# A change to a kernel

A Trainium2 kernel in raw Bass. Each change is traced through the code before it is run; then its result is given, and at the end why.

## The inputs

From the reference program:

~~~python
kernel_name = 'mk_flamingo_gated_d2_seqx_r8_10b4d6'
~~~

The reference program's inputs, by name, type and shape:

~~~text
x: float32 [4, 256, 256]
ctx_1024: float32 [4, 1601, 128]
mask_BxS2_bf1: bool [4, 1601]
g_xattn: float32 [2]
g_ffn: float32 [2]
L0_xattn_Wq: float32 [256, 256]
L0_xattn_bq: float32 [256]
L0_xattn_Wk: float32 [128, 256]
L0_xattn_bk: float32 [256]
L0_xattn_Wv: float32 [128, 256]
L0_xattn_bv: float32 [256]
L0_xattn_Wkv_dca: float32 [128, 512]
L0_xattn_bkv_dca: float32 [512]
L0_xattn_qn_w: float32 [16]
L0_xattn_qn_b: float32 [16]
L0_xattn_kn_w: float32 [16]
L0_xattn_kn_b: float32 [16]
L0_xattn_kn_dca_w: float32 [16]
L0_xattn_kn_dca_b: float32 [16]
L0_xattn_Wo: float32 [256, 256]
L0_xattn_bo: float32 [256]
L0_ffn_sw1: float32 [128, 256]
L0_ffn_swg: float32 [128, 256]
L0_ffn_sw2: float32 [256, 128]
L0_ffn_rw1: float32 [16, 128, 64]
L0_ffn_rwg: float32 [16, 128, 64]
L0_ffn_rw2: float32 [16, 64, 128]
L0_ffn_Wg: float32 [16, 256]
L0_ffn_Wdown: float32 [64, 256]
L0_ffn_Wup: float32 [256, 64]
L0_ffn_biases: float32 [16]
L1_xattn_Wq: float32 [256, 2048]
L1_xattn_Wk: float32 [128, 1024]
L1_xattn_Wv: float32 [128, 1024]
L1_xattn_Wo: float32 [2048, 256]
L1_ffn_W_up: float32 [1024, 256]
L1_ffn_W_gate: float32 [1024, 256]
L1_ffn_W_down: float32 [256, 1024]
~~~

## The kernel

This version passes the check below. Parts that the changes do not touch are left out, as marked.

~~~python
from contextlib import ExitStack
import concourse.bass as bass
from concourse import mybir
F32 = mybir.dt.float32
BF16 = mybir.dt.bfloat16
U8 = mybir.dt.uint8
ALU = mybir.AluOpType
ACT = mybir.ActivationFunctionType
AX = mybir.AxisListType
B, S, D, KD = 4, 256, 256, 128
PR0 = [1, 1, 1, 2]
FOLD0 = 4
WST = 2
LEAD = 17
S2, NDCA = 1601, 16
NMAIN = S2 - NDCA
NKT = 13
TAIL = S2 - 12 * 128
TMAIN = NMAIN - 12 * 128
H = 16
NT = B * S // 128
E = 16
SCALE1 = 1.0 / float(128.0 ** 0.5)
NEG = 1e30
INS = ["x", "ctxT", "ctxk", "mrow", "mcol", "mtail", "gates", "wk0", "wv0", "wo0", "bo0", "prm",
       "sw1T", "swgT", "sw2T", "rw1T", "rwgT", "rw2T", "WgT", "WdT", "WuT", "bias_e",
       "wqT1", "wkT1", "wvT1", "wo1", "wup", "wgate", "wdown", "ident", "seld", "rsel"]
class Lane:
    def __init__(self, eng, sem):
        self.eng, self.sem, self.n, self.seen = eng, sem, 0, {}
    def wait(self, *after):
        for t in after:
            if t is None:
                continue
            if isinstance(t, list):
                self.wait(*t)
                continue
            sem, v = t
            if self.seen.get(id(sem), 0) < v:
                self.seen[id(sem)] = v
                self.eng.wait_ge(sem, v)
    def do(self, f, *after, sig=True):
        self.wait(*after)
        ins = f()
        if not sig:
            return None
        self.n += 1
        ins.then_inc(self.sem, 1)
        return (self.sem, self.n)
    def last(self):
        return (self.sem, self.n) if self.n else None
def program(nc, a, out):
    root = ExitStack()
    with root:
        def sem(name):
            return root.enter_context(nc.semaphore(name))
        engines = (("pe", nc.tensor), ("dve", nc.vector), ("act", nc.scalar), ("pool", nc.gpsimd), ("sp", nc.sync))
        pe, dve, act, pool, sp = (Lane(e, sem("s_" + n)) for n, e in engines)
        V, T, A, G = nc.vector, nc.tensor, nc.scalar, nc.gpsimd
        nd = [0]
        arena = root.enter_context(nc.sbuf_tensor("arena", [128, 207 * 256], F32))
        class Region:
            def __init__(self, lo, hi=207 * 1024):
                self.at, self.hi = lo, hi
        keep = Region(0)
        def sb(name, shape, dt=F32, region=keep):
            n = 1
            for v in shape[1:]:
                n *= v
            size = (n * {F32: 4, BF16: 2, U8: 1}[dt] + 63) // 64 * 64
            lo = region.at
            region.at += size
            assert region.at <= region.hi, (name, region.at, region.hi)
            t_ = arena[0:shape[0], lo // 4:(lo + size) // 4]
            if dt != F32:
                t_ = t_.bitcast(dt)
            t_ = t_[:, 0:n]
            if len(shape) > 2:
                ax = "abcde"[:len(shape) - 1]
                t_ = t_.rearrange(f"p ({' '.join(ax)}) -> p {' '.join(ax)}", **dict(zip(ax, shape[1:])))
            return t_
        def load(dst, src, *after, lane=None):
            nd[0] += 1
            s = sem(f"d{nd[0]}")
            lane = lane or sp
            lane.wait(*after)
            eng = nc.sync if lane is sp else nc.gpsimd
            eng.dma_start(dst, src).then_inc(s, 16)
            return (s, 16)
        class Counted:
            def __init__(self, name):
                self.s, self.n = sem(name), 0
            def start(self, dst, src, *after):
                sp.wait(*after)
                self.n += 16
                nc.sync.dma_start(dst, src).then_inc(self.s, 16)
                return (self.s, self.n)
        def mm(out_, lhsT, rhs, *after, start=True, stop=True, sig=True):
            return pe.do(lambda: T.matmul(out_, lhsT, rhs, start=start, stop=stop, skip_group_check=True),
                         *after, sig=sig)
        def tp(out_, in_, idn, *after, sig=True):
            return pe.do(lambda: T.transpose(out_, in_, idn), *after, sig=sig)
        def barrier():
            ts = [l.last() for l in (pe, dve, act, pool)]
            for l in (pe, dve, act, pool, sp):
                l.wait(ts)
        BK = [root.enter_context(nc.psum_tensor(f"BK{i}", [128, 512], F32)) for i in range(8)]
        BANKS = [b_[:, :] for b_ in BK]
        MB = [BK[4], BK[5]]
        MI = BK[7]
        MBf = [None, None]
        x_sb = sb("x_sb", [128, NT, D])
        idn = sb("idn", [128, 128])
# ... lines 114 to 125 left out
        def ln_batch(b, hold, key, done):
            sl = slice(2 * b, 2 * b + 2)
            t = None
            for i in (2 * b, 2 * b + 1):
                t1 = dve.do(lambda: V.bn_stats(bns[:, i, :], x_sb[:, i, :]), x_tok[i], xnf[0])
                t = dve.do(lambda: V.bn_aggr(mv[:, i, :], bns[:, i, :]), t1)
            t = act.do(lambda: A.activation(rsq[:, sl], mv[:, sl, 1], ACT.Sqrt, bias=cst[:, 0:1]), t, t_c0)
            yield
            tr = dve.do(lambda: V.reciprocal(rst[:, sl], rsq[:, sl]), t)
            for k, i in enumerate((2 * b, 2 * b + 1)):
                t = dve.do(lambda: V.tensor_scalar(xn[:, k, :], x_sb[:, i, :], mv[:, i, 0:1], rst[:, i:i + 1],
                                                   ALU.subtract, ALU.mult), tr, xnf[0])
            yield
            for k in range(2):
                for c in range(2):
                    j = 2 * c + k
                    t1 = tp(BK[7][:, 128 * j:128 * j + 128], xn[:, k, 128 * c:128 * c + 128], idn[:, :], t, hold[key],
                            t_id, sig=(k + c == 2))
            xnf[0] = t1
            hold[key] = done[b] = act.do(lambda: A.copy(xnT[:, :, 256 * b:256 * b + 256],
                                                        BK[7][:, :].rearrange("p (c n) -> p c n", c=2)), t1)
            yield
        KB = 1024
# ... lines 149 to 164 left out
        Q = sb("Q", [128, 2, 8, 512], BF16, L0b)
# ... lines 166 to 173 left out
        NP = 6
# ... lines 175 to 180 left out
        on = sb("on", [128, 16, 16], F32, L0a)
# ... lines 182 to 202 left out
        for lo, hi in ((0, 2), (2, 7)):
            wk3 = wk[:, lo:hi, :].rearrange("p a (h d) -> p (a h) d", d=16)
            ws = wsum[:, 16 * lo:16 * hi]
            t = dve.do(lambda: V.tensor_reduce(ws, wk3, AX.X, ALU.add), t_wk)
            t_wkc.append(dve.do(lambda: V.scalar_tensor_tensor(
                out=wk3, in0=ws.unsqueeze(2).to_broadcast([128, 16 * (hi - lo), 16]), scalar=-1.0 / 16, in1=wk3,
                op0=ALU.mult, op1=ALU.add), t))
        t_rsb = act.do(lambda: A.copy(rsb[:, :, :, :].rearrange("p a b n -> p (a b) n"), rsf), t_rs)
        t_va = []
        for i in range(2):
            t_va.append(pool.do(lambda: G.memset(va[:, i, 0:12, :, 16:17], 1.0)))
            t = pool.do(lambda: G.memset(va[:, i, 12, :, :], 0.0))
            t_va.append(pool.do(lambda: G.memset(va[0:TMAIN, i, 12, :, 16:17], 1.0), t))
        t_q0 = pool.do(lambda: G.memset(Q[:, :, :, :], 0.0))
        t_ss = pool.do(lambda: G.memset(ss[:, :, :], 16.0))
        t_pv0 = dve.do(lambda: V.memset(BK[6][:, :], 0.0))
        t_vone = []
        for i in range(2):
            t_vone.append(dve.do(lambda: V.tensor_scalar(vd[0:TAIL, i, :, 16:17], va[0:TAIL, i, 0, :, 16:17],
                                                         prm[0:TAIL, 8:9], None, ALU.mult), t_va, t_prm))
        lnx = {}
        def grp(ap):
            return ap.rearrange("p (h d) -> p h d", d=16)
        fr = {"bank": {7: None}, "X": [None, None], "xi": 0, "bi": 0, "sq": [t_rsb, t_rsb], "si": 0, "kt": None, "qt": None,
              "kc": None, "kcq": None, "ss": t_ss, "kst": [None, None], "va": [None, None], "Q": [None, None],
              "ctx": [None, None], "PV": t_pv0}
        ktok, qtok, vtok, rowtok0 = {}, {}, {}, {}
        def prep(b, banks):
# ... lines 231 to 233 left out
            def bank():
                i = banks[fr["bi"] % len(banks)]
                fr["bi"] += 1
                return i, BK[i], fr["bank"].get(i)
            def stats(lo, hi, n, t):
                k = fr["si"] % 2
                fr["si"] += 1
                s4 = sq[0:n, 4 * k:4 * k + hi - lo, :]
                t1 = act.do(lambda: A.activation(s4, kc[0:n, lo:hi, :], ACT.Square), t, fr["sq"][k])
                yield
                if b == 0:
                    fr["sq"][k] = dve.do(lambda: V.tensor_reduce(
                        ss[0:n, lo:hi, :], s4.rearrange("p k (h d) -> p k h d", d=16), AX.X, ALU.add), t1, fr["ss"])
                    return fr["sq"][k]
                sv = s4.rearrange("p k (h d) -> p (k h) d", d=16)
                for w in (8, 4, 2):
                    t1 = pool.do(lambda: G.tensor_tensor(sv[:, :, 0:w], sv[:, :, 0:w], sv[:, :, w:2 * w], ALU.add), t1)
                fr["sq"][k] = pool.do(lambda: G.tensor_tensor(
                    ss[0:n, lo:hi, :].rearrange("p k h -> p (k h)").unsqueeze(2), sv[:, :, 0:1], sv[:, :, 1:2], ALU.add),
                    t1, fr["ss"])
                return fr["sq"][k]
            def queries():
                yield from ln_batch(b, fr["bank"], 7, lnx)
                for t2 in range(2):
                    i, bk, bf_ = bank()
                    tok = b * S + t2 * 128
                    mm(bk[:, 0:256], xnT[:, 0, tok:tok + 128], wk[:, 2, :], bf_, lnx[b], t_wkc[1], start=True, stop=False, sig=False)
                    t = mm(bk[:, 0:256], xnT[:, 1, tok:tok + 128], wk[:, 3, :], start=False, stop=True)
                    fr["bank"][i] = t = dve.do(lambda: V.tensor_tensor(kc[:, 14 + t2, :], bk[:, 0:256], wk[:, 6, :],
                                                                       ALU.add), t, fr["kcq"])
                    tq0.append(t)
                    yield
            st, tq0 = [], []
# ... lines 267 to 307 left out
            def scaled(lo, hi, n):
                v = kc[0:n, lo:hi, :].rearrange("p k (h d) -> p (k h) d", d=16)
                eng, ob = (pool, G) if b else (dve, V)
                return eng.do(lambda: ob.tensor_tensor(
                    v, v, ss[0:n, lo:hi, :].rearrange("p k h -> p (k h)").unsqueeze(2)
                    .to_broadcast([n, (hi - lo) * 16, 16]), ALU.mult), t_r)
# ... lines 314 to 317 left out
            def scale_out(bk, i, fill, n, wcol):
                k = fr["xi"] % 2
                fr["xi"] += 1
                fr["bank"][i] = tx = act.do(lambda: A.activation(
                    Xt[:, k, 0:n], bk, ACT.Identity, scale=prm[:, wcol:wcol + 1], bias=prm[:, wcol + 1:wcol + 2]), fill,
                    t_prm, fr["X"][k])
                return k, n, tx
            def split(x_, hi, lo, after):
                k, n, tx = x_
                th = dve.do(lambda: V.tensor_copy(hi, Xt[:, k, 0:n]), tx, after)
                eng, ob = (pool, G) if n > 100 and b else (dve, V)
                fr["X"][k] = eng.do(lambda: ob.tensor_tensor(lo, Xt[:, k, 0:n], hi, ALU.subtract), th)
                return fr["X"][k]
# ... lines 331 to 401 left out
        rowd = [nc.dram_tensor(f"rowd{i}", (16, 128), BF16, kind="Internal").ap() for i in range(2)]
# ... lines 403 to 493 left out
        def out0(b, qd, tpv):
            fr["PV"] = t = act.do(lambda: A.copy(oT[:, :], BK[6][:, :]), tpv, oTf[0])
            yield
            MI_ = BK[7]
# ... lines 498 to 532 left out
            yield
        def chain(*gens):
            for g in gens:
                if g is not None:
                    yield from g
# ... lines 538 to 579 left out
        def router_parts(l_rw):
            old = [pe.last(), act.last(), dve.last()]
            t_rh = pool.do(lambda: G.tensor_copy(rwh[:, :, :], rwf[:, :, :]), *l_rw, old)
            return t_rh, pool.do(lambda: G.tensor_tensor(rwl[:, :, :], rwf[:, :, :], rwh[:, :, :], ALU.subtract), t_rh)
        preps = {0: prep(0, [0, 1, 2, 3, 7])}
        def need(b, p):
            while (b, p) not in ktok:
                next(preps[b])
        LAG0 = 2
        NS0 = 16 * NKT
        mxs = chain(*[max0(g // 4, g % 4, need) for g in range(16)])
        og, nmx, ln0 = iter(()), [0], {}
        def maxima(half):
            while nmx[0] * 26 < (2 * (s_ + LEAD) + half) * 29:
                next(mxs, None)
                nmx[0] += 1
        for s_ in range(-LEAD, NS0 + LAG0):
            kt = s_ % 13
            b, qd = s_ // 52, (s_ // 13) % 4
            if s_ >= 0 and s_ < NS0:
                while (b, qd) not in rowtok0:
                    next(mxs)
                    nmx[0] += 1
                if kt == 0 and qd == 0:
                    for _ in preps[b]:
                        pass
                    if b == B - 1:
                        lf = moe_loads(fr["kst"][0], fr["ctx"][0])
# ... lines 608 to 611 left out
                for _ in range(PR0[s_ % 4]):
                    if b + 1 < B:
                        next(preps[b + 1], None)
            elif s_ < 0:
                next(preps[0], None)
                next(preps[0], None)
            maxima(1)
            if LAG0 <= s_:
                t = value0(s_ - LAG0, lambda: maxima(2))
                sv = s_ - LAG0
                if sv % 13 == 12:
                    for _ in og:
                        pass
                    bv, qv = sv // 52, (sv // 13) % 4
                    og = chain(out0(bv, qv, t), ln_batch(bv, fr["bank"], 7, ln0) if qv == 3 else None)
                    next(og)
                else:
                    next(og, None)
            maxima(2)
        for _ in og:
            pass
        barrier()
        l_w1, l_wd, l_wg, l_be, l_am, l_rw, l_sel, l_r2, l_w2, l_wu = lf
        bf = [None] * 8
        M1 = sb("M1", [128, 2, H, 128], F32, MN)
        N1 = sb("N1", [128, H, D], F32, MN)
        cth = sb("cth", [128, B, S2], BF16, CT)
        ctl = sb("ctl", [128, B, S2], BF16, CT)
        wq1 = sb("wq1", [128, H, D], F32, W1)
# ... lines 641 to 651 left out
        def fold(hs):
            for h in hs:
                for dt in range(2):
                    mm(BANKS[7][:, 128 * dt:128 * dt + 128], wq1[:, h, 128 * dt:128 * dt + 128], wk1[:, h // 2, :], l_wq,
                       l_wk, bf[7], sig=False)
                t = mm(BANKS[7][:, 256:512], wv1[:, h // 2, :], wo1[:, h, :], l_wv, l_wo)
                act.do(lambda: A.copy(M1[:, :, h, :], BANKS[7][:, 0:256].rearrange("p (c n) -> p c n", c=2)), t)
                bf[7] = act.do(lambda: A.copy(N1[:, h, :], BANKS[7][:, 256:512]))
                yield
        def context():
            t_ct = {}
            lc = {0: load(ctf[0], a["ctxT"][0])}
            for b in range(B):
                if b + 1 < B:
                    lc[b + 1] = load(ctf[(b + 1) % 2], a["ctxT"][b + 1], t_ct.get(b - 1), t_rl)
                for _ in range(4):
                    yield
                th = dve.do(lambda: V.tensor_copy(cth[:, b, :], ctf[b % 2]), lc[b])
                t_ct[b] = pool.do(lambda: G.tensor_tensor(ctl[:, b, :], ctf[b % 2], cth[:, b, :], ALU.subtract), th)
                yield
        t_sel = dve.do(lambda: V.tensor_copy(sel[:, :, :], seF[:, 0:E].unsqueeze(2).to_broadcast([128, E, 128])), l_sel)
        for i in range(NT):
            for c in range(2):
                t = mm(BANKS[6][:, 16 * i:16 * i + 16], xnT[:, c, 128 * i:128 * i + 128], wg_[:, c, :], l_wg, ln0[i // 2],
                       start=(c == 0), stop=(c == 1), sig=(c == 1 and i == NT - 1))
        lg = BANKS[6][:, 0:NT * E].rearrange("p (t e) -> p t e", e=E)
        tpr = act.do(lambda: A.activation(pr[:, :, :], lg, ACT.Sigmoid), t)
# ... lines 679 to 681 left out
        t = dve.do(lambda: V.tensor_tensor(pb[:, :, :], pr[:, :, :], be[:, :].unsqueeze(1).to_broadcast([128, NT, E]),
                                           ALU.add), tpr, l_be)
        side = fold(range(H))
        t8 = [dve.do(lambda: V.max(m8[:, i, :], pb[:, i, :]), t) for i in range(NT)]
        HX = {"rr": [None, None], "hh": [None] * 3}
        t_xl, t_hs, xlf = [None, None], [None, None], None
        for ch in range(2):
# ... lines 689 to 701 left out
            t_xl[ch] = xlf = dve.do(lambda: V.scalar_tensor_tensor(
                out=xl[:, ch, :], in0=xlH[:, :], scalar=amk[:, 9:10], in1=xlX[:, :], op0=ALU.mult, op1=ALU.add), t, l_am)
            bf[kb] = t1 = dve.do(lambda: V.tensor_tensor(tt_[:, ch, :], BANKS[kb], r2[:, ch, :], ALU.mult), tr, tm)
            t_hs[ch] = HX["rr"][ch] = pool.do(lambda: G.tensor_tensor(hsh[:, ch, :], tt_[:, ch, :], r2[:, ch, :],
                                                                      ALU.mult), t1, t_rl)
            if ch == 0:
                t9 = [dve.do(lambda: V.match_replace(pw[:, i, :], m8[:, i, :], pb[:, i, :], -3e38), t8[i])
                      for i in range(NT)]
                t = dve.do(lambda: V.tensor_tensor(pb[:, :, :], pb[:, :, :], pw[:, :, :], ALU.not_equal), t9[-1])
                t = dve.do(lambda: V.tensor_tensor(pr[:, :, :], pb[:, :, :], pr[:, :, :], ALU.mult), t)
                t = dve.do(lambda: V.tensor_reduce(sm[:, :], pr[:, :, :], AX.X, ALU.add), t)
                t = dve.do(lambda: V.reciprocal(smr[:, :], sm[:, :]), t)
                t_pw = dve.do(lambda: V.scalar_tensor_tensor(out=pw[:, :, :], in0=pr[:, :, :], scalar=2.5,
                                                             in1=smr[:, :].unsqueeze(2).to_broadcast([128, NT, E]),
                                                             op0=ALU.mult, op1=ALU.mult), t)
        for _ in range(FOLD0):
            next(side)
        t1 = dve.do(lambda: V.tensor_copy(hb[:, 0, :, :], pw[:, :, :]), t_pw)
        t = dve.do(lambda: V.tensor_copy(pw3[:, :, 0, :], hb[:, 0, :, :]), t1)
        t = dve.do(lambda: V.tensor_tensor(pw[:, :, :], pw[:, :, :], pw3[:, :, 0, :], ALU.subtract), t)
        t = dve.do(lambda: V.tensor_copy(hb[:, 1, :, :], pw[:, :, :]), t)
        t = dve.do(lambda: V.tensor_copy(pw3[:, :, 1, :], hb[:, 1, :, :]), t)
        t = dve.do(lambda: V.tensor_tensor(pw3[:, :, 2, :], pw[:, :, :], pw3[:, :, 1, :], ALU.subtract), t)
        t_wT = [None, None]
        for half in range(2):
            for i in range(4):
                tk = 4 * half + i
                tt = tp(BK[6][0:64, 128 * i:128 * i + 128], pw3[:, tk, :, :].rearrange("p a e -> p (a e)"), idn[:, :],
                        t, t_z3, bf[6], sig=(i == 3))
            bf[6] = t_wT[half] = act.do(lambda: A.copy(wT[0:64, 512 * half:512 * half + 512], BK[6][0:64, :]), tt, t_wz)
        ln1, t_ac = {}, [None, None]
        def up(e, ch):
            k = e % 2
            g1, g2, g3 = 3 * k, 3 * k + 1, 3 * k + 2
            for m, gb in ((1, g2), (0, g1)):
                mm(BANKS[gb], rwh[:, m, 128 * e:128 * e + 128], xl[:, ch, :], t_xl[ch], t_rh, bf[gb], start=True,
                   stop=False, sig=False)
                t = mm(BANKS[gb], rwl[:, m, 128 * e:128 * e + 128], xl[:, ch, :], t_rl, start=False, stop=True)
                if m == 1:
                    tg_ = t
            tb = mm(BANKS[g3], sel[:, e, :], wT[:, 512 * ch:512 * ch + 512], t_sel, t_wT[ch], t_wz, bf[g3])
            bf[g2] = t1 = act.do(lambda: A.activation(rr[:, k, :], BANKS[g2], ACT.Relu), tg_, HX["rr"][k])
            t2 = act.do(lambda: A.activation(r2[:, k, :], rr[:, k, :], ACT.Square), t1)
            bf[g1] = HX["rr"][k] = t3 = dve.do(lambda: V.tensor_tensor(tt_[:, k, :], BANKS[g1], r2[:, k, :], ALU.mult),
                                               t2, t)
            s3 = (16 * ch + e) % 3
            bf[g3] = t4 = dve.do(lambda: V.tensor_tensor(hh[:, s3, :], BANKS[g3], tt_[:, k, :], ALU.mult), t3, tb,
                                 HX["hh"][s3])
            return t4
        def tail(ch, banks):
            for i in range(4):
                bk, off = banks[i]
                o = BANKS[bk][:, off:off + 256]
                mm(o, hsh[:, ch, 128 * i:128 * i + 128], w2[:, :], t_hs[ch], l_w2, bf[bk], start=True, stop=False,
                   sig=False)
                t = mm(o, xlX[0:64, 128 * i:128 * i + 128], wu_[0:64, :], t_ac[ch], l_wu, start=False, stop=True)
                tk = 4 * ch + i
                bf[bk] = x_tok[tk] = dve.do(lambda: V.scalar_tensor_tensor(
                    out=x_sb[:, tk, :], in0=o, scalar=tg[:, 2:3], in1=x_sb[:, tk, :], op0=ALU.mult, op1=ALU.add),
                    t, x_tok[tk])
                yield
            HX["acc"] = t
        hist0, ctx_side = [], context()
        for s_ in range(2 * E + 2):
            if s_ < 2 * E:
                hist0.append(up(s_ % E, s_ // E))
            if s_ >= 2:
                p, k = s_ - 2, (s_ - 2) % 3
                HX["hh"][k] = mm(BANKS[6][0:64, :], rw2[:, p % E, :], hh[:, k, :], hist0[p], l_r2, bf[6],
                                 start=(p % E == 0), stop=(p % E == E - 1))
                if p % E == E - 1:
# ... lines 773 to 775 left out
                    if ch == 0:
                        side = chain(side, tail(0, [(7, 0), (7, 256)] * 2), ln_batch(0, bf, 7, ln1),
                                     ln_batch(1, bf, 7, ln1))
            next(side, None)
            next(ctx_side, None)
        for _ in chain(side, ctx_side, tail(1, [(i, 0) for i in range(4)])):
            pass
        barrier()
        CK, L1 = Region(80 * KB, 107 * KB), Region(107 * KB)
# ... lines 785 to 798 left out
        def values(b):
            lk = [load(ckf[:, 0:12, :], a["ctxk"][b, 0:1536, :].rearrange("(k p) d -> p k d", p=128), l_ck.get(b - 1)),
                  load(ckf[0:TAIL, 12, :], a["ctxk"][b, 1536:S2, :])]
            yield
            tk = []
            for m, lo, hi in ((128, 0, 6), (128, 6, 12), (TAIL, 12, 13)):
                th = act.do(lambda: A.copy(ckh[0:m, b, lo:hi, :], ckf[0:m, lo:hi, :]), lk)
                tk.append(pool.do(lambda: G.tensor_tensor(ckl[0:m, b, lo:hi, :], ckf[0:m, lo:hi, :],
                                                          ckh[0:m, b, lo:hi, :], ALU.subtract), th))
                yield
            l_ck[b] = tk
            yield
        ones = sb("ones", [128, 128], F32, L1)
        onb = sb("onb", [128, 128], BF16, L1)
        mrw = sb("mrw", [128, 2, 512], BF16, L1)
        mng = sb("mng", [4, 2, 128], BF16, L1)
        qh = sb("qh", [128, 3, 512], BF16, L1)
        ql = sb("ql", [128, 3, 512], BF16, L1)
        junk = sb("junk", [128, 512], BF16, L1)
        mtl = sb("mtl", [128, 4, TAIL], F32, L1)
        mp1 = sb("mp1", [128, 4, 4], F32, L1)
        mm1 = sb("mm1", [128, 4], F32, L1)
        NR = 4
        P1 = [sb(f"P1_{i}", [128, 512], F32, L1) for i in range(NR)]
        Ph = [sb(f"Ph_{i}", [128, 512], BF16, L1) for i in range(NR)]
        Pl = [sb(f"Pl_{i}", [128, 512], BF16, L1) for i in range(NR)]
        acc = sb("acc", [128, 2, 512], F32, L1)
        dn = sb("dn", [128, 8], F32, L1)
        dg = sb("dg", [128, 4, 128], F32, L1)
        rc = sb("rc", [128, 512], F32, L1)
        oN = sb("oN", [128, H, S], F32, L1)
        tw = [sb(f"tw{i}", [128, 2048], BF16, L1) for i in range(3)]
        wr = sb("wr", [128, 2048], F32, L1)
        qa = sb("qa", [128, 1024], F32, L1)
        qb_ = sb("qb_", [128, 1024], F32, L1)
        asum = sb("asum", [128, 3], F32, L1)
        sc = sb("sc", [128, 3], F32, L1)
        hs_ = sb("hs_", [128, 3, 2], F32, L1)
        on1 = sb("on1", [128, 128], F32, L1)
        t_o1 = pool.do(lambda: G.memset(on1[:, :], 1.0 / (1024 * 256)))
        t_tw = []
        def ternary():
            for i, name in enumerate(("wup", "wgate", "wdown")):
                lw = load(wr[:, :], a[name], t_tw[-1:])
                yield
                t = dve.do(lambda: V.tensor_reduce(asum[:, i:i + 1], wr[:, :], AX.X, ALU.add,
                                                   apply_absolute_value=True), lw)
                yield
                t = mm(PJ[:, 0:1], on1[:, :], asum[:, i:i + 1], t, t_o1, PJf[0])
                PJf[0] = t = dve.do(lambda: V.tensor_scalar(sc[:, i:i + 1], PJ[:, 0:1], 1e-8, None, ALU.add), t)
                t1 = dve.do(lambda: V.tensor_scalar(hs_[:, i, 0:1], sc[:, i:i + 1], 0.5, None, ALU.mult), t)
                t2 = dve.do(lambda: V.tensor_scalar(hs_[:, i, 1:2], sc[:, i:i + 1], -0.5, None, ALU.mult), t)
                yield
                for c in range(2):
                    w_ = slice(1024 * c, 1024 * c + 1024)
                    tp_ = t_tw[-1:]
                    t3 = dve.do(lambda: V.tensor_scalar(qa[:, :], wr[:, w_], hs_[:, i, 0:1], None, ALU.is_gt), t1, tp_)
                    yield
                    t4 = dve.do(lambda: V.tensor_scalar(qb_[:, :], wr[:, w_], hs_[:, i, 1:2], None, ALU.is_lt), t2, tp_)
                    t_tw.append(pool.do(lambda: G.tensor_tensor(tw[i][:, w_], qa[:, :], qb_[:, :], ALU.subtract), t3,
                                        t4))
                    yield
        t_on = pool.do(lambda: G.memset(ones[:, :], 1.0))
        t_ob = pool.do(lambda: G.memset(onb[:, :], 1.0))
        t_mr0 = pool.do(lambda: G.memset(mrw[:, :, :], 0.0))
        S1, PV1, DN1, PJ = [BANKS[0], BANKS[1]], [BANKS[2], BANKS[3]], BANKS[6], BANKS[7]
        S1f, PV1f, DN1f, PJf = [None, None], [None, None], [None], [None]
        MBf = [None, None]
        mask_tok = {}
        l_m8 = [load(mb8[:, :], a["mrow"][0].partition_broadcast(128))]
        mask_free = [None]
        NG = B * 8
        qf = [None] * 3
        qt1 = {}
        row1 = [Counted("s_r1a"), Counted("s_r1b")]
        mrf = [None, None]
        mngf = [None, None]
        rowtok = {}
        def mask_load(b):
            mask_tok[b] = dve.do(lambda: V.tensor_scalar(mbc[:, :], mb8[:, :], 1.0, NEG, ALU.subtract, ALU.mult),
                                 l_m8[0], mask_free[0])
            if b + 1 < B:
                l_m8[0] = load(mb8[:, :], a["mrow"][b + 1].partition_broadcast(128), mask_tok[b])
        def qproj(g):
            b, r = g // 8, g % 3
            for j in range(2):
                h = 2 * (g % 8) + j
                for dt in range(2):
                    t = mm(PJ[:, 256 * j:256 * j + 256], M1[:, dt, h, :], xnT[:, dt, S * b:S * b + S], PJf[0],
                           ln1[b],
                           start=(dt == 0), stop=(dt == 1), sig=(dt == 1))
                yield
            t1 = act.do(lambda: A.copy(qh[:, r, :], PJ), t, qf[r])
            PJf[0] = t2 = dve.do(lambda: V.tensor_tensor(ql[:, r, :], PJ, qh[:, r, :], ALU.subtract), t1)
            qt1[g] = t2
            yield
        mpc = [None]
        jk = [None]
        def max1(g):
            b, r, par = g // 8, g % 3, g % 2
            if g % 8 == 0:
                mask_load(b)
            last = None
            for u in range(4):
                lhs = qh[:, r, 128 * u:128 * u + 128]
                for c in range(3):
                    i = mi[0] % 2
                    mi[0] += 1
                    t = mm(MB[i][:, :], lhs, cth[:, b, 512 * c:512 * c + 512], MBf[i], qt1[g])
                    last = MBf[i] = dve.do(lambda u=u, c=c, i=i: V.tensor_tensor_reduce(
                        out=junk[:, :], in0=MB[i][:, :], in1=mbc[:, 512 * c:512 * c + 512], scale=1.0,
                        scalar=-3e38, op0=ALU.add, op1=ALU.max, accum_out=mp1[:, u, c:c + 1]), t, mask_tok[b], mpc[0],
                        jk[0])
                    jk[0] = last
                    yield
            i = mi[0] % 2
            mi[0] += 1
            for u in range(4):
                t = mm(MB[i][:, TAIL * u:TAIL * u + TAIL], qh[:, r, 128 * u:128 * u + 128], cth[:, b, 1536:S2], MBf[i],
                       sig=(u == 3))
            MBf[i] = t = dve.do(lambda: V.tensor_tensor(
                mtl[:, :, :], MB[i][:, 0:4 * TAIL].rearrange("p (u n) -> p u n", u=4),
                mbc[:, 1536:S2].unsqueeze(1).to_broadcast([128, 4, TAIL]), ALU.add), t)
            t = dve.do(lambda: V.tensor_reduce(mp1[:, :, 3], mtl[:, :, :], AX.X, ALU.max), t)
            mask_free[0] = t
            mpc[0] = t = dve.do(lambda: V.tensor_reduce(mm1[:, :], mp1[:, :, :], AX.X, ALU.max), t, last)
            yield
            t = tp(PJ[0:4, 0:128], mm1[:, :], idn[:, :], t, PJf[0])
            PJf[0] = t = dve.do(lambda: V.tensor_scalar(mng[:, par, :], PJ[0:4, 0:128], -1e20, -1.0, ALU.max, ALU.mult), t,
                                mngf[par])
            yield
            mngf[par] = tw_ = bnc[par].start(rowd[par][0:4, :], mng[:, par, :], t)
            rowtok[g] = row1[par].start(mrw[0:1, par, :], rowd[par][0:4, :].rearrange("(o u) n -> o (u n)", o=1), tw_,
                                        mrf[par], t_mr0)
            yield
        p1f = [None] * NR
        phf = [None] * NR
        LAG = 3
        accf = [None, None]
        p1c = [0]
        rcf = [None]
        MR = [2, 2, 2, 2, 1, 1, 1, 1, 1, 1, 1, 2, 2]
        def scores1(g, kt):
            b, r, par = g // 8, g % 3, g % 2
            n = 128 if kt < 12 else TAIL
            i = stc[0] % 2
            stc[0] += 1
            ks = slice(128 * kt, 128 * kt + n)
            o = S1[i][0:n, :]
            mm(o, cth[:, b, ks], qh[:, r, :], S1f[i], qt1[g], start=True, stop=False, sig=False)
            mm(o, cth[:, b, ks], ql[:, r, :], start=False, stop=False, sig=False)
            mm(o, ctl[:, b, ks], qh[:, r, :], start=False, stop=False, sig=False)
            t = mm(o, onb[:, 0:n], mrw[:, par, :], rowtok[g], start=False, stop=True)
            if kt == NKT - 1:
                qf[r] = mrf[par] = t
            k = p1c[0] % NR
            p1c[0] += 1
            S1f[i] = te = act.do(lambda: A.activation(
                P1[k][0:n, :], o, ACT.Exp, scale=SCALE1, bias=mcb[0:n, b, kt:kt + 1]), t, p1f[k])
            th = act.do(lambda: A.copy(Ph[k][0:n, :], P1[k][0:n, :]), te, phf[k])
            if kt == 1:
                k0, te0 = hist[-1][0], hist[-1][3]
                accd[g] = hist[-1][4] = pool.do(lambda: G.tensor_tensor(acc[:, par, :], P1[k0][:, :], P1[k][:, :],
                                                                        ALU.add), te, te0, accf[par])
            elif kt > 1:
                accd[g] = pool.do(lambda: G.tensor_tensor(acc[0:n, par, :], acc[0:n, par, :], P1[k][0:n, :], ALU.add),
                                  te, accd[g])
            hist.append([k, n, th, te, accd.get(g)])
        def rest1(s_):
            k, n, th, te, tad = hist[s_]
            if s_ % 13 in (2, 5, 8, 11):
                tl = pool.do(lambda: G.tensor_tensor(Pl[k][0:n, :], P1[k][0:n, :], Ph[k][0:n, :], ALU.subtract), th,
                             phf[k])
            else:
                tl = dve.do(lambda: V.tensor_tensor(Pl[k][0:n, :], P1[k][0:n, :], Ph[k][0:n, :], ALU.subtract), th,
                            phf[k])
            hist[s_][2] = tl
            p1f[k] = [tl, tad]
        def value1(s_):
            g, kp = s_ // NKT, s_ % NKT
            b, par = g // 8, g % 2
            k, n, tl, te, _ = hist[s_]
            mm(PV1[par], ckh[0:n, b, kp, :], Ph[k][0:n, :], tl, l_ck[b], PV1f[par], start=(kp == 0), stop=False,
               sig=False)
            mm(PV1[par], ckl[0:n, b, kp, :], Ph[k][0:n, :], start=False, stop=False, sig=False)
            phf[k] = pvt[g] = mm(PV1[par], ckh[0:n, b, kp, :], Pl[k][0:n, :], start=False, stop=(kp == NKT - 1))
# ... lines 985 to 987 left out
        def out1(g):
            b, par = g // 8, g % 2
            ta = accd[g]
            for u in range(4):
                t = mm(DN1[:, 128 * u:128 * u + 128], acc[:, par, 128 * u:128 * u + 128], ones[:, :], ta, DN1f[0],
                       sig=(u == 3))
            accf[par] = t
            t = dve.do(lambda: V.tensor_scalar(dn[:, 0:4], DN1.rearrange("p (u n) -> p u n", u=4)[:, :, 0], 1e-30, None,
                                               ALU.max), t)
            DN1f[0] = t
            t = dve.do(lambda: V.reciprocal(dn[:, 4:8], dn[:, 0:4]), t)
            t = pool.do(lambda: G.tensor_tensor(dg[:, :, :], idn[:, :].unsqueeze(1).to_broadcast([128, 4, 128]),
                                                dn[:, 4:8].unsqueeze(2).to_broadcast([128, 4, 128]), ALU.mult), t, dgf[0])
            yield
            yield
            dgf[0] = t = mm(DN1, ones[:, :], dg[:, :, :].rearrange("p u n -> p (u n)"), t, DN1f[0])
            DN1f[0] = t = act.do(lambda: A.copy(rc[:, :], DN1), t, rcf[0])
            yield
            h = 2 * (g % 8)
            PV1f[par] = rcf[0] = t = dve.do(lambda: V.tensor_tensor(
                oN[:, h:h + 2, :].rearrange("p h n -> p (h n)"), PV1[par], rc[:, :], ALU.mult), t, pvt[g], oNf[0])
            yield
            if g % 8 < 7:
                return
            for t2 in range(2):
                for h in range(H):
                    tt = mm(PJ[:, 0:256], oN[:, h, 128 * t2:128 * t2 + 128], N1[:, h, :], t, PJf[0], start=(h == 0),
                            stop=(h == H - 1), sig=(h == H - 1))
                i = 2 * b + t2
                PJf[0] = x_tok[i] = dve.do(lambda: V.scalar_tensor_tensor(
                    out=x_sb[:, i, :], in0=PJ[:, 0:256], scalar=tg[:, 1:2], in1=x_sb[:, i, :], op0=ALU.mult,
                    op1=ALU.add), tt, x_tok[i])
                yield
            oNf[0] = tt
        for g in range(2):
            for _ in qproj(g):
                pass
        for _ in chain(values(0), max1(0)):
            pass
        ln2 = {}
        bg = chain(values(1), ln_batch(2, PJf, 0, ln1), ln_batch(3, PJf, 0, ln1), values(2), values(3), ternary())
        NS = NG * NKT
        mg = og = iter(())
        for s_ in range(NS + LAG + 1):
            g, kt = s_ // NKT, s_ % NKT
            if kt == 0:
                for _ in mg:
                    pass
                mg = chain(max1(g + 1) if g + 1 < NG else None, qproj(g + 2) if g + 2 < NG else None)
            if kt == LAG + 2 and s_ > NKT:
                for _ in og:
                    pass
                og = chain(out1(g - 1), ln_batch((g - 1) // 8, PJf, 0, ln2) if g % 8 == 0 else None)
            if s_ < NS:
                scores1(g, kt)
            if 1 <= s_ <= NS:
                rest1(s_ - 1)
            for _ in range(MR[kt]):
                next(mg, None)
            if kt > LAG + 1:
                next(og, None)
            if kt % 4 == 1:
                next(bg, None)
            if LAG <= s_ < NS + LAG:
                value1(s_ - LAG)
        for _ in og:
            pass
        for _ in chain(out1(NG - 1), bg):
            pass
        barrier()
        F1 = Region(base, 107 * KB)
        xh = sb("xh", [128, 2, 2, 512], BF16, F1)
        xlo = sb("xlo", [128, 2, 2, 512], BF16, F1)
        NF = 3
        sg = sb("sg", [128, NF, 512], F32, F1)
        u1 = sb("u1", [128, NF, 512], F32, F1)
        hf = sb("hf", [128, NF, 512], F32, F1)
        hhi = sb("hhi", [128, 2, 8, 512], BF16, F1)
        hlo = sb("hlo", [128, 2, 8, 512], BF16, F1)
        fin = sb("fin", [128, NT, D], F32, F1)
        gs = sb("gs", [128, 1], F32, F1)
        bf = [None] * 8
        t_gs = dve.do(lambda: V.tensor_tensor(gs[:, :], tg[:, 3:4], sc[:, 2:3], ALU.mult))
        up = tw[0][:, :].rearrange("p (c e) -> p c e", c=2)
        ga = tw[1][:, :].rearrange("p (c e) -> p c e", c=2)
        dw = tw[2][:, :].rearrange("p (e d) -> p e d", e=8)
        outd = out.rearrange("b (t p) d -> p b t d", p=128)
        stores, t_x2, t_h2, f1f = [], {}, {}, [[None, None] for _ in range(NF)]
        def halves(ch):
            tok = slice(512 * ch, 512 * ch + 512)
            t = act.do(lambda: A.copy(xh[:, ch, :, :], xnT[:, :, tok]), ln2[2 * ch], ln2[2 * ch + 1])
            t_x2[ch] = t, dve.do(lambda: V.tensor_tensor(xlo[:, ch, :, :], xnT[:, :, tok], xh[:, ch, :, :],
                                                         ALU.subtract), t)
            yield
        def hidden(ch, e, k):
            b0, b1 = 2 * k, 2 * k + 1
            es = slice(128 * e, 128 * e + 128)
            for w, bk in ((up, b0), (ga, b1)):
                for x_, tx, c, s0, s1 in ((xh, 0, 0, True, False), (xh, 0, 1, False, False), (xlo, 1, 0, False, False),
                                          (xlo, 1, 1, False, True)):
                    t = mm(BANKS[bk], w[:, c, es], x_[:, ch, c, :], t_x2[ch][tx], bf[bk], start=s0, stop=s1, sig=s1)
                if w is up:
                    tu = t
            t1 = act.do(lambda: A.activation(sg[:, k, :], BANKS[b0], ACT.Sigmoid, scale=sc[:, 0:1]), tu, f1f[k][0])
            bf[b0] = t2 = dve.do(lambda: V.scalar_tensor_tensor(
                out=u1[:, k, :], in0=BANKS[b0], scalar=sc[:, 0:1], in1=sg[:, k, :], op0=ALU.mult, op1=ALU.mult), t1)
            bf[b1] = f1f[k][0] = t3 = dve.do(lambda: V.scalar_tensor_tensor(
                out=hf[:, k, :], in0=BANKS[b1], scalar=sc[:, 1:2], in1=u1[:, k, :], op0=ALU.mult, op1=ALU.mult),
                t2, t, f1f[k][1])
            t4 = act.do(lambda: A.copy(hhi[:, ch, e, :], hf[:, k, :]), t3)
            eng, ob = (pool, G) if e < 6 else (dve, V)
            f1f[k][1] = t5 = eng.do(lambda: ob.tensor_tensor(hlo[:, ch, e, :], hf[:, k, :], hhi[:, ch, e, :],
                                                             ALU.subtract), t4)
            t_h2.setdefault(ch, []).append(t5)
        def project(ch, banks):
            for i in range(4):
                bk, off = banks[i]
                tk = 4 * ch + i
                o = BANKS[bk][:, off:off + 256]
                for e in range(8):
                    for part in (hhi, hlo):
                        t = mm(o, part[:, ch, e, 128 * i:128 * i + 128], dw[:, e, :], t_h2[ch][e], bf[bk],
                               start=(e == 0 and part is hhi), stop=(e == 7 and part is hlo),
                               sig=(e == 7 and part is hlo))
                bf[bk] = tf = dve.do(lambda: V.scalar_tensor_tensor(
                    out=fin[:, tk, :], in0=o, scalar=gs[:, 0:1], in1=x_sb[:, tk, :], op0=ALU.mult, op1=ALU.add), t, t_gs)
                if i % 2:
                    stores.append(load(outd[:, tk // 2, :, :], fin[:, tk - 1:tk + 1, :], tf))
                yield
        side = chain(ln_batch(B - 1, bf, 7, ln2), halves(1))
        next(side)
        for _ in halves(0):
            pass
        next(side)
        for n in range(16):
            ch, e = n // 8, n % 8
            if n == 8:
                for _ in side:
                    pass
                side = project(0, [(6, 0), (7, 0)] * 2)
            hidden(ch, e, n % NF)
            if n in (1, 2, 3, 10, 12, 14):
                next(side, None)
        for _ in chain(side, project(1, [(6, 0), (7, 0), (0, 0), (1, 0)])):
            pass
        sp.wait(stores)
        barrier()
def layout(i):
    import numpy as np
    def f(n):
        return np.asarray(i[n])
    def kt(w, c=2):
        return w.reshape(c, 128, -1).transpose(1, 0, 2)
    z, o = np.zeros, np.ones
    g = "L0_xattn_"
    wm = np.concatenate([f(g + "Wk"), f(g + "Wv")], 1).reshape(128, 16, 2, 16)
    bm = np.concatenate([f(g + "bk"), f(g + "bv")], 0).reshape(16, 2, 16)
    wd, bd = f(g + "Wkv_dca"), f(g + "bkv_dca")
    bc = lambda v: np.broadcast_to(v.reshape(1, 1, 256), (128, 1, 256))
    wk0 = np.concatenate([wm[:, :, 0].reshape(128, 1, 256), wd[:, None, 0:256], kt(f(g + "Wq")),
                          bc(bm[:, 0]), bc(bd[0:256]), bc(f(g + "bq"))], 1)
    wv0 = np.concatenate([wm[:, :, 1].reshape(128, 1, 256), wd[:, None, 256:512], bc(bm[:, 1]), bc(bd[256:512])], 1)
    def col(w):
        return np.tile(w, 8)
    fz = z(128, np.float32)
    om, od = fz.copy(), fz.copy()
    om[[48, 112]] = 1
    od[[49, 113]] = 1
    rsel = z((128, 4, 4, 128), np.float32)
    for p in range(4):
        for r in range(2):
# ... lines 1159 to 1193 left out
    }
    return {k: np.ascontiguousarray(v) for k, v in out.items()}
def kernel(**inputs):
    import concourse.bacc as _bacc
# ... lines 1198 to 1202 left out
    for name in INS:
        v = laid[name]
        arrays[f"in_{name}"] = v
        aps[name] = nc.dram_tensor(f"in_{name}", v.shape, _mybir.dt.from_np(v.dtype), kind="ExternalInput").ap()
    out = nc.dram_tensor("out_0", (4, 256, 256), _mybir.dt.float32, kind="ExternalOutput").ap()
    program(nc, aps, out)
    r = _run(nc, [arrays], core_ids=[0])
    return r.results[0]["out_0"]
~~~

## The check

Each version is built for the chip and then run in the instruction-level simulator with its race detector on. The run must end, and the outputs must be finite and agree with the reference within bounds. A version can fail by a data race, a semaphore race, a deadlock, NaN or inf, wrong values, a read of memory that it has not written, or a refusal by the build. The simulator fills memory that was never written with NaN and refuses most reads of bytes that still belong to an earlier tile. The race detector takes semaphore waits and drains, with what follows from them, as order. Queue order serves between TensorE's matmuls and transposes, except in the row-tile case below; on another engine it does not order a compute instruction's write after an earlier compute instruction's read, whatever the distance. It also counts as data races, when nothing orders them, two engines on one PSUM bank and 32-partition quadrant, reads included; two matmuls from different row tiles of one tiling mode into one bank and quadrant; and two Pool instructions in which different Q7 cores both read or both write the same 16 partitions, the cores being counted from each operand's start partition. A wait on an engine's compute instruction covers its earlier compute instructions. Most reads of SBUF or PSUM bytes last written under another tensor's name are refused, padding included.

## Change 1, to the kernel above

~~~diff
--- before.py
+++ after.py
@@ -12,6 +12,10 @@
 FOLD0 = 4
 WST = 2
 LEAD = 17
+MW = 1
+QW = 2
+LEAD1 = 5
+ITEMS1 = 20
 S2, NDCA = 1601, 16
 NMAIN = S2 - NDCA
 NKT = 13
@@ -832,6 +836,7 @@
         qa = sb("qa", [128, 1024], F32, L1)
         qb_ = sb("qb_", [128, 1024], F32, L1)
         asum = sb("asum", [128, 3], F32, L1)
+        as4 = sb("as4", [128, 4], F32, L1)
         sc = sb("sc", [128, 3], F32, L1)
         hs_ = sb("hs_", [128, 3, 2], F32, L1)
         on1 = sb("on1", [128, 128], F32, L1)
@@ -841,8 +846,11 @@
             for i, name in enumerate(("wup", "wgate", "wdown")):
                 lw = load(wr[:, :], a[name], t_tw[-1:])
                 yield
-                t = dve.do(lambda: V.tensor_reduce(asum[:, i:i + 1], wr[:, :], AX.X, ALU.add,
-                                                   apply_absolute_value=True), lw)
+                for q in range(4):
+                    t = dve.do(lambda: V.tensor_reduce(as4[:, q:q + 1], wr[:, 512 * q:512 * q + 512], AX.X, ALU.add,
+                                                       apply_absolute_value=True), lw)
+                    yield
+                t = dve.do(lambda: V.tensor_reduce(asum[:, i:i + 1], as4[:, :], AX.X, ALU.add), t)
                 yield
                 t = mm(PJ[:, 0:1], on1[:, :], asum[:, i:i + 1], t, t_o1, PJf[0])
                 PJf[0] = t = dve.do(lambda: V.tensor_scalar(sc[:, i:i + 1], PJ[:, 0:1], 1e-8, None, ALU.add), t)
@@ -869,7 +877,7 @@
         mask_free = [None]
         NG = B * 8
         qf = [None] * 3
-        qt1 = {}
+        qt1, qt1h = {}, {}
         row1 = [Counted("s_r1a"), Counted("s_r1b")]
         mrf = [None, None]
         mngf = [None, None]
@@ -887,11 +895,11 @@
                     t = mm(PJ[:, 256 * j:256 * j + 256], M1[:, dt, h, :], xnT[:, dt, S * b:S * b + S], PJf[0],
                            ln1[b],
                            start=(dt == 0), stop=(dt == 1), sig=(dt == 1))
-                yield
             t1 = act.do(lambda: A.copy(qh[:, r, :], PJ), t, qf[r])
             PJf[0] = t2 = dve.do(lambda: V.tensor_tensor(ql[:, r, :], PJ, qh[:, r, :], ALU.subtract), t1)
-            qt1[g] = t2
-            yield
+            qt1[g], qt1h[g] = t2, t1
+            for _ in range(QW):
+                yield
         mpc = [None]
         jk = [None]
         def max1(g):
@@ -904,7 +912,7 @@
                 for c in range(3):
                     i = mi[0] % 2
                     mi[0] += 1
-                    t = mm(MB[i][:, :], lhs, cth[:, b, 512 * c:512 * c + 512], MBf[i], qt1[g])
+                    t = mm(MB[i][:, :], lhs, cth[:, b, 512 * c:512 * c + 512], MBf[i], qt1h[g])
                     last = MBf[i] = dve.do(lambda u=u, c=c, i=i: V.tensor_tensor_reduce(
                         out=junk[:, :], in0=MB[i][:, :], in1=mbc[:, 512 * c:512 * c + 512], scale=1.0,
                         scalar=-3e38, op0=ALU.add, op1=ALU.max, accum_out=mp1[:, u, c:c + 1]), t, mask_tok[b], mpc[0],
@@ -923,6 +931,8 @@
             mask_free[0] = t
             mpc[0] = t = dve.do(lambda: V.tensor_reduce(mm1[:, :], mp1[:, :, :], AX.X, ALU.max), t, last)
             yield
+            for _ in range(MW):
+                yield
             t = tp(PJ[0:4, 0:128], mm1[:, :], idn[:, :], t, PJf[0])
             PJf[0] = t = dve.do(lambda: V.tensor_scalar(mng[:, par, :], PJ[0:4, 0:128], -1e20, -1.0, ALU.max, ALU.mult), t,
                                 mngf[par])
@@ -937,7 +947,6 @@
         accf = [None, None]
         p1c = [0]
         rcf = [None]
-        MR = [2, 2, 2, 2, 1, 1, 1, 1, 1, 1, 1, 2, 2]
         def scores1(g, kt):
             b, r, par = g // 8, g % 3, g % 2
             n = 128 if kt < 12 else TAIL
@@ -1027,13 +1036,17 @@
         ln2 = {}
         bg = chain(values(1), ln_batch(2, PJf, 0, ln1), ln_batch(3, PJf, 0, ln1), values(2), values(3), ternary())
         NS = NG * NKT
-        mg = og = iter(())
+        og, nm1 = iter(()), [0]
+        mgs = chain(*[gen(g + n) for g in range(NG) for gen, n in ((max1, 1), (qproj, 2)) if g + n < NG])
+        def maxima1(half):
+            while nm1[0] * 26 < (2 * (s_ + LEAD1) + half) * ITEMS1:
+                next(mgs, None)
+                nm1[0] += 1
         for s_ in range(NS + LAG + 1):
             g, kt = s_ // NKT, s_ % NKT
-            if kt == 0:
-                for _ in mg:
-                    pass
-                mg = chain(max1(g + 1) if g + 1 < NG else None, qproj(g + 2) if g + 2 < NG else None)
+            while g < NG and g not in rowtok:
+                next(mgs)
+                nm1[0] += 1
             if kt == LAG + 2 and s_ > NKT:
                 for _ in og:
                     pass
@@ -1042,14 +1055,14 @@
                 scores1(g, kt)
             if 1 <= s_ <= NS:
                 rest1(s_ - 1)
-            for _ in range(MR[kt]):
-                next(mg, None)
+            maxima1(1)
             if kt > LAG + 1:
                 next(og, None)
             if kt % 4 == 1:
                 next(bg, None)
             if LAG <= s_ < NS + LAG:
                 value1(s_ - LAG)
+            maxima1(2)
         for _ in og:
             pass
         for _ in chain(out1(NG - 1), bg):
@@ -1089,11 +1102,18 @@
                 if w is up:
                     tu = t
             t1 = act.do(lambda: A.activation(sg[:, k, :], BANKS[b0], ACT.Sigmoid, scale=sc[:, 0:1]), tu, f1f[k][0])
+            rest()
             bf[b0] = t2 = dve.do(lambda: V.scalar_tensor_tensor(
                 out=u1[:, k, :], in0=BANKS[b0], scalar=sc[:, 0:1], in1=sg[:, k, :], op0=ALU.mult, op1=ALU.mult), t1)
             bf[b1] = f1f[k][0] = t3 = dve.do(lambda: V.scalar_tensor_tensor(
                 out=hf[:, k, :], in0=BANKS[b1], scalar=sc[:, 1:2], in1=u1[:, k, :], op0=ALU.mult, op1=ALU.mult),
                 t2, t, f1f[k][1])
+            late.append((ch, e, k, t3))
+        late = []
+        def rest():
+            if not late:
+                return
+            ch, e, k, t3 = late.pop()
             t4 = act.do(lambda: A.copy(hhi[:, ch, e, :], hf[:, k, :]), t3)
             eng, ob = (pool, G) if e < 6 else (dve, V)
             f1f[k][1] = t5 = eng.do(lambda: ob.tensor_tensor(hlo[:, ch, e, :], hf[:, k, :], hhi[:, ch, e, :],
@@ -1115,9 +1135,9 @@
                     stores.append(load(outd[:, tk // 2, :, :], fin[:, tk - 1:tk + 1, :], tf))
                 yield
         side = chain(ln_batch(B - 1, bf, 7, ln2), halves(1))
-        next(side)
         for _ in halves(0):
             pass
+        next(side)
         next(side)
         for n in range(16):
             ch, e = n // 8, n % 8
@@ -1128,6 +1148,7 @@
             hidden(ch, e, n % NF)
             if n in (1, 2, 3, 10, 12, 14):
                 next(side, None)
+        rest()
         for _ in chain(side, project(1, [(6, 0), (7, 0), (0, 0), (1, 0)])):
             pass
         sp.wait(stores)
~~~

### Trace

1. Hunks in order.
 - Constants MW=1, QW=2, LEAD1=5, ITEMS1=20.
 - `as4` [128,4] F32 is added to region L1.
 - `ternary` replaces one 2048-wide reduce by four 512-wide reduces into `as4` plus one reduce into `asum`.
 - `qt1h` is added. `qproj` loses its yield per `j`, publishes `qt1[g], qt1h[g] = t2, t1`, and yields QW times.
 - `max1` waits on `qt1h[g]` and gets MW more yields before `tp(PJ[0:4...`.
 - `MR` and the per-group `mg` are removed. One chain `mgs` is advanced by `maxima1(half)`, with a guard on `rowtok`.
 - FFN: the `hhi`/`hlo` work moves into `rest()`, fed by `late`. One `next(side)` moves after `halves(0)`. A final `rest()` is added.

2. `as4`. It grows L1 by 64 bytes. The printed L1 tensors come to about 82 KB of the 100 KB region and lines 785 to 798 are left out, so the total cannot be formed; the growth is small. The final reduce waits on `t` of q=3, which covers q=0..2 on DVE. Could the next weight's write to `as4[:, 0:1]` meet the previous read? It waits on `lw`, whose load waited on `t_tw[-1:]`, a Pool op that waited on `t3` and `t4`, both DVE ops after the `asum` reduce. Ordered. All operands are F32 in SBUF on DVE.

3. `bg` length. `ternary` goes from 7 to 11 yields per weight, 33 in total. With three `values` (5 each) and two `ln_batch` (3 each), `bg` has 54 items. The loop offers 3 per group over 32 groups. `ln1[2]` and `ln1[3]` exist after 11 items, in group 3, long before `qproj(16)`. Closed.

4. `qproj` into PJ. Both column halves are now filled with no yield, then copied by ACT and subtracted by DVE, and `PJf[0] = t2`. The second `start=True` clears bits only after the first group has finished. Closed.

5. Does `qt1h` suffice for `max1`? The `mm` calls of `max1` read `qh[:, r, ...]` and `cth` only, and `t1` is the ACT copy that writes `qh`. `scores1` reads `ql` too and still waits on `qt1[g]`, which follows `t1`. Closed for the first write of the slot.

6. Reuse of the `qh`/`ql` slots. There are three, `r = g % 3`. The overwriting copy is `act.do(lambda: A.copy(qh[:, r, :], PJ), t, qf[r])`, and `qf[r]` is set only by `if kt == NKT - 1: qf[r] = mrf[par] = t` inside `scores1`. So `qproj(g+2)` must be emitted after `scores1(g-1, 12)`, that is at s ≥ 13g-1. The removed code built the `qproj(g+2)` generator only at kt == 0 of group g, which guaranteed this. Does the new pacing?

7. Items per block of `mgs`, where block g is `max1(g+1)` then `qproj(g+2)`. `max1` yields 4*3=12 times, once after `mm1`, once for MW, once after `mng` and once after `rowtok`: 16. `qproj` yields 2. The block has 18 items. `rowtok[g+1]` is emitted in item 18g+16, and the whole of `qproj(g+2)` in item 18g+17.

8. Pace. `while nm1[0] * 26 < (2 * (s_ + LEAD1) + half) * ITEMS1` gives 40/26 items per step, 20 per 13 steps. Blocks hold 18, so the chain gains 2 items per group, and nothing in `maxima1` caps it. The guard `while g < NG and g not in rowtok` only pushes forward.

9. First trip, s=0: half 1 gives 11*20=220, so 9 items; half 2 gives 240, so 10 items. Block 0's `qproj(2)` (item 17) writes the unused slot 2. Block 1: `qproj(3)` is item 35 and needs s ≥ 12. At s=11 after half 2: 34*20=680, 27 items. Fine. Block 4: `qproj(6)` is item 89 and must come at s ≥ 51. At s=50: 112*20=2240, 87 items. Fine, narrowly.

10. Block 5: `qproj(7)` is item 107, slot 7 % 3 = 1, previously held by group 4. `scores1(4, 12)` is at s=64. At s=63, half 1: 137*20=2740 and 105*26=2730, so item 106 runs. Half 2: 138*20=2760 and 106*26=2756, so item 107 runs. `qproj(7)` is therefore emitted at the end of s=63, one step before `scores1(4, 12)`.

11. Waits at that point. `qf[1]` still holds the token of `scores1(1, 12)`. The ACT copy into `qh[:, 1, :]` waits on its PE product, which covers PE work up to s=63. Next, `scores1(4, 12)` issues `mm(o, cth[:, b, ks], qh[:, r, :], S1f[i], qt1[g], ...)`. `qt1[4]` is long satisfied, and `S1f[i]` is the exp of s=62, queued on ACT before the copy. `rowtok[4]` is old as well. PE therefore has no wait reaching the ACT write of `qh[:,1]` or the DVE write of `ql[:,1]`, and these writes do not wait for the s=64 reads. Read and write are unordered.

12. Same step, `mrw`. Item 106 is `rowtok[6] = row1[0].start(mrw[0:1, 0, :], ..., mrf[par], t_mr0)`. `mrf[0]` holds the token of `scores1(2, 12)`. `scores1(4, 12)` at s=64 reads `mrw[:, 0, :]` and waits only for `rowtok[4]`. The DMA write and the PE read are unordered too. As a semaphore matter: PE waited for 48 on this semaphore at s=52, and the path to the new DMA passes through a later PE transpose, so increments are not mixed here.

13. Does anything later restore the order? The lead keeps growing by 2 items per group until `mgs` runs out, so many later groups lose their q slot and `mrw` row as well. Values would be wrong too, because scores of the old group read the new group's q.

14. FFN. `hidden(n)` calls `rest()` for item n-1 before its own DVE ops. `t_h2[0]` gets its eighth entry inside n=8, and `project(0)` first advances at n=10. The last entry comes from the final `rest()` before `project(1)`. `f1f[k][1]` is set before k is reused three steps later. The moved `next(side)` touches only `ln_batch` and comes before its use in `halves(1)`. Closed.

15. Weighing. The fault of steps 10 to 12 is fixed by emission arithmetic, independent of engine timing: `mrw[0]`, `qh[1]` and `ql[1]` are rewritten with no order against the matmuls of `scores1(4, 12)`. The race detector should report this in the second attention layer, before any output comparison, where wrong values would be the secondary effect. The forecast is a data race.

Verdict before the run: it fails with a data race (chance of passing: 4 in 100).

### Result

The version failed with a data race.

~~~text
RaceCondition: Single-core race (core 0)
WRITE(arena) without proper synchronization with prior op READ(arena) which is PE instruction #3466, but this WRITE is only synchronized with PE instructions through #3451. The current op is SDMA packets on HWDGE queue of SP (qSPDynamicHW) engines 0 (#107 on engine 0).
Prior Instruction I-9945 :  PE Matmult out=[dt.float32@BK0_set:[[512, 65], [1, 512]]] in=[dt.bfloat16@arena_set+62752:[[105984, 128], [1, 512]], dt.bfloat16@arena_set+62624:[[105984, 128], [1, 65]]] start_tensor_calc=False stop_tensor_calc=True tile_size=(128, 128) tile_position=(0, 0)  update:S[s_pe]++1
Current Instruction I-9927 :  SP DMACopy wait:S[s_bn0]>=192 out=[dt.bfloat16@arena_set+62752:[[105984, 1], [1, 512]]] in=[dt.bfloat16@rowd0_set:[[512, 1], [1, 512]]] queue=qSPDynamicHW mode=Copy oob_is_err=True cce_op=AluOpType.bypass single_packet=False ant_dge_precooked=True  update:S[s_r1a]+=16
~~~

## Trying a fix

Step 12 found this. The current op, I-9927 on `s_r1a`, is the `rowtok[6]` DMA into `mrw[0:1, 0, :]`; PE #3466 (I-9945, 65 rows) is the last `mrw` matmul of `scores1(4, 12)`. `ITEMS1 = 20` outruns 18-item blocks; pace must equal block length.

~~~diff
--- before.py
+++ after.py
@@ -16,5 +16,5 @@
 QW = 2
 LEAD1 = 5
-ITEMS1 = 20
+ITEMS1 = 15 + MW + QW
 S2, NDCA = 1601, 16
 NMAIN = S2 - NDCA
~~~

With 18 items per 13 steps the lead stays constant. `rowtok[k]` starts at s=13k-8 and `qproj(k+1)` at 13k-7, both after `scores1(k-2, 12)` at 13k-14, so `mrf` and `qf` hold the right tokens. `mrw` rows still precede their use at 13k. `ln1[2]` exists before `qproj(16)` at s=188. The risk is a hidden second fault, perhaps in the FFN deferral or left-out lines; the printed waits there look complete. Chance of passing: 90 in 100.

The patched version passed the check.

The run confirms that `ITEMS1` at 18 clears the report; it was not run on a chip. The patch cures the fault: `mrf` and `qf` now hold the tokens of the true last readers. It gives up the lead that grew by 2 items per group. "pace must equal block length" is too strong: a lower pace with the guard, or a cap on the chain, could also keep the order. The forecast's step numbers recount correctly.

## Why change 1 failed

A wait on `mrf[par]` or `qf[r]` covers only the token held when the overwrite is emitted, so that overwrite has to follow the emission of the slot's last reader. The old loop built each group's generators at kt 0, and this protected both slots.

The rule comes from the code's token bookkeeping and the detector's message. A chip is exposed too: the Trainium skill's architecture overview calls unsynchronised access to one memory a real hazard. The DMA can replace the `mrw` row before PE reads it. Whether values actually change was not shown.

The trace in hindsight. Steps 7, 8, 10 and 12 decided it and hold: 18 items against 20 per group, then the emission before `scores1(4, 12)` and the stale token.

The message bears out the `mrw` half. The second fault, `qh[1]` and `ql[1]` in steps 10 and 11, is not named by the message. The patched version lacks it, since `qproj(g+2)` then falls at s=13g+6, after 13g-1. Step 13's wrong values were not shown, because the detector stopped the run first. The space total that step 2 left open raised no fault in the passing run.

To carry over. When a per-group generator restart is replaced by one paced chain, count the items per group against the pace. Then check that each overwrite is still emitted after the last read whose token (`mrf`, `qf`) it is meant to wait on.
